# A change to a kernel

A Trainium2 kernel in raw Bass for eight cores. Each change is traced through the code before it is run; then its result is given, and at the end why.

## The inputs

From the reference program:

~~~python
kernel_name = 'mk_macaron_d1_jaxref_1024_bb3f45'
def setup_inputs(seed: int = 0):
    np.random.seed(seed)
    _w = jnp.asarray
    def _L0_attn_setup():
        import jax, jax.numpy as jnp
        import numpy as np
        B, S, E, H = (4, 4096, 1024, 16)
        D = E // H
        def _xavier(key, out_f, in_f):
            lim = float(np.sqrt(6.0 / (in_f + out_f)))
            return jax.random.uniform(key, (out_f, in_f), jnp.float32, -lim, lim)
        def _feature_map(t):
            return jax.nn.elu(t) + 1.0
        key = jax.random.key(seed)
        ks = jax.random.split(key, 9)
        x = jax.random.normal(ks[0], (B, S, E), jnp.float32)
        Wq = _xavier(ks[1], E, E)
        Wk = _xavier(ks[2], E, E)
        Wv = _xavier(ks[3], E, E)
        Wo = _xavier(ks[4], E, E)
        bq = jnp.zeros((E,), jnp.float32)
        bk = jnp.zeros((E,), jnp.float32)
        bv = jnp.zeros((E,), jnp.float32)
        bo = jnp.zeros((E,), jnp.float32)
        return {'x': x, 'Wq': Wq, 'bq': bq, 'Wk': Wk, 'bk': bk, 'Wv': Wv, 'bv': bv, 'Wo': Wo, 'bo': bo}
    _L0_attn_in = _L0_attn_setup()
    def _L0_ffn_setup():
        import jax, jax.numpy as jnp
        import numpy as np
        DIM = 1024
        MOE_HID = 512
        SHARED_HID = 2048
        N_EXPERTS = 16
        TOP_K = 2
        NORM_TOPK_PROB = True
        key = jax.random.key(seed)
        ks = jax.random.split(key, 9)
        s = 0.02
        x = jax.random.normal(ks[0], (2, 1024, DIM), dtype=jnp.float32)
        Wg = jax.random.normal(ks[1], (N_EXPERTS, DIM), dtype=jnp.float32) * s
        We_gate = jax.random.normal(ks[2], (N_EXPERTS, MOE_HID, DIM), dtype=jnp.float32) * s
        We_up = jax.random.normal(ks[3], (N_EXPERTS, MOE_HID, DIM), dtype=jnp.float32) * s
        We_down = jax.random.normal(ks[4], (N_EXPERTS, DIM, MOE_HID), dtype=jnp.float32) * s
        Ws_gate = jax.random.normal(ks[5], (SHARED_HID, DIM), dtype=jnp.float32) * s
        Ws_up = jax.random.normal(ks[6], (SHARED_HID, DIM), dtype=jnp.float32) * s
        Ws_down = jax.random.normal(ks[7], (DIM, SHARED_HID), dtype=jnp.float32) * s
        Wsg = jax.random.normal(ks[8], (1, DIM), dtype=jnp.float32) * s
        return {'x': x, 'Wg': Wg, 'We_gate': We_gate, 'We_up': We_up, 'We_down': We_down, 'Ws_gate': Ws_gate, 'Ws_up': Ws_up, 'Ws_down': Ws_down, 'Wsg': Wsg}
    _L0_ffn_in = _L0_ffn_setup()
    _d = {
        "L0_attn_x": _L0_attn_in["x"],
        "L0_attn_Wq": _L0_attn_in["Wq"],
        "L0_attn_bq": _L0_attn_in["bq"],
        "L0_attn_Wk": _L0_attn_in["Wk"],
        "L0_attn_bk": _L0_attn_in["bk"],
        "L0_attn_Wv": _L0_attn_in["Wv"],
        "L0_attn_bv": _L0_attn_in["bv"],
        "L0_attn_Wo": _L0_attn_in["Wo"],
        "L0_attn_bo": _L0_attn_in["bo"],
        "L0_ffn_Wg": _L0_ffn_in["Wg"],
        "L0_ffn_We_gate": _L0_ffn_in["We_gate"],
        "L0_ffn_We_up": _L0_ffn_in["We_up"],
        "L0_ffn_We_down": _L0_ffn_in["We_down"],
        "L0_ffn_Ws_gate": _L0_ffn_in["Ws_gate"],
        "L0_ffn_Ws_up": _L0_ffn_in["Ws_up"],
        "L0_ffn_Ws_down": _L0_ffn_in["Ws_down"],
        "L0_ffn_Wsg": _L0_ffn_in["Wsg"],
    }
    _x0 = _d["L0_attn_x"]
    _d["L0_attn_x"] = jax.random.normal(jax.random.fold_in(jax.random.key(seed), 1), (8, 2048, 1024), dtype=_x0.dtype)
    del _x0
    return _d
~~~

## The kernel

This version passes the check below. Parts that the changes do not touch are left out, as marked.

~~~python
import numpy as np
from contextlib import ExitStack
import concourse.bass as bass
import concourse.mybir as mybir
from concourse.bass_utils import run_bass_kernel_spmd
F32 = mybir.dt.float32
BF16 = mybir.dt.bfloat16
I32 = mybir.dt.int32
AF = mybir.ActivationFunctionType
ALU = mybir.AluOpType
AX = mybir.AxisListType
D = 1024
T = 2048
KC = D // 128
NCH = T // 128
HID = 512
NEXP = 16
LN_EPS = 1e-5
Z_EPS = 1e-6
BIG = 3.0e38
LANES = 3
STEPS = 16
LSTEPS = (16, 16, 15)
NSLOT = 47
NBLK = 48
NYS = (24, 23)
NROW = NSLOT * 128
SKIP = 65536.0
# ... lines 29 to 36 stand in the diff
    step = p // LANES
    return (step, NSLOT - 1 - step, 16 + step)[p % LANES]
def build():
    nc = bass.Bass("TRN2", target_bir_lowering=False)
    x_in = nc.dram_tensor("x_in", [T, D], F32, kind="ExternalInput")
    Wq_d = nc.dram_tensor("Wq_d", [128, KC * D], F32, kind="ExternalInput")
    Wk_d = nc.dram_tensor("Wk_d", [128, KC * D], F32, kind="ExternalInput")
    Wv_d = nc.dram_tensor("Wv_d", [128, KC * D], F32, kind="ExternalInput")
    Wo_d = nc.dram_tensor("Wo_d", [128, KC * D], F32, kind="ExternalInput")
    bq_d = nc.dram_tensor("bq_d", [128, KC], F32, kind="ExternalInput")
    bk_d = nc.dram_tensor("bk_d", [1, D], F32, kind="ExternalInput")
    bv_d = nc.dram_tensor("bv_d", [1, D], F32, kind="ExternalInput")
    bo_d = nc.dram_tensor("bo_d", [1, D], F32, kind="ExternalInput")
    wg_d = nc.dram_tensor("wg_d", [128, KC * 17], F32, kind="ExternalInput")
    WgA = nc.dram_tensor("WgA", [NEXP * 128, 4096], F32, kind="ExternalInput")
    WuA = nc.dram_tensor("WuA", [NEXP * 128, 4096], F32, kind="ExternalInput")
    WdA = nc.dram_tensor("WdA", [NEXP * 128, 4096], F32, kind="ExternalInput")
    Ss_d = nc.dram_tensor("Ss_d", [16, 128, 2048], F32, kind="ExternalInput")
    Wsd_d = nc.dram_tensor("Wsd_d", [128, 16 * D], F32, kind="ExternalInput")
    out = nc.dram_tensor("out", [T, D], F32, kind="ExternalOutput")
    xn_d = nc.dram_tensor("xn_d", [T, D], BF16)
    y_d = nc.dram_tensor("y_d", [NROW, D], F32)
    x1_d = nc.dram_tensor("x1_d", [T, D], F32)
    x2_d = nc.dram_tensor("x2_d", [T, D], F32)
    R1 = 16512
    R2 = R1 + 65536
    W3 = R2 + 32768
    SS = W3 + 73728
    WK = SS + 16384
    def at(name, off, shape, dtype=F32):
        return nc.alloc_sbuf_tensor_at(name, shape, dtype, offset=off)
    hsh = at("hsh", R1, [128, 16, T], BF16)
    xnTa = at("xnTa", R1, [128, KC, T], BF16)
    xn_tok = at("xn_tok", R1 + 32768, [128, NCH, D], BF16)
# ... lines 71 to 85 left out
    Qf = [at(f"Qf{i}", W3 + 8192 * i, [128, KC, 512], BF16) for i in range(2)]
    x1r = [at(f"x1r{i}", off, [128, D]) for i, off in
           enumerate((W3 + 32768, W3 + 36864, W3 + 40960, W3 + 69632, WK + 12288, WK))]
    Mw = at("Mw", W3 + 49152, [128, KC, D], BF16)
    KVTbd = at("KVTbd", W3 + 65536, [128, KC, 128], BF16)
    esel = at("esel", W3 + 67584, [16, KC * 128], BF16)
    ss = [at(f"ss{i}", SS + 4096 * i, [128, 2048], BF16) for i in range(4)]
    wk = at("wk", SS, [128, KC, D], BF16)
    ysb = [at(f"ysb{i}", WK + 4096 * i, [128, D]) for i in range(2)]
    hT = at("hT", WK + 8192, [128, 512], BF16)
    ht = at("ht", WK + 9216, [128, 512], BF16)
    sg = at("sg", WK + 10240, [128, 512], BF16)
    xgT = at("xgT", WK + 11264, [128, KC, 128], BF16)
    xg = [at(f"xg{i}", WK + 13312 + 2048 * i, [128, D], BF16) for i in range(3)]
    ssg = at("ssg", WK + 19456, [128, 512], BF16)
    iotaC = at("iotaC", WK + 20992, [128, 32])
    rL = at("rL", WK, [128, 17 * 16])
    rA = at("rA", WK + 1088, [128, 256])
    rB = at("rB", WK + 2112, [128, 256])
    oh1 = at("oh1", WK + 3136, [128, 256])
    oh2 = at("oh2", WK + 4160, [128, 256])
    rM = at("rM", WK + 5184, [128, 272], BF16)
    rk = at("rk", WK + 5728, [128, 272])
    rT = at("rT", WK + 6816, [128, 256])
    cmp = at("cmp", WK + 7840, [128, 768])
    m1 = at("m1", WK + 10912, [128, 16])
    m2 = at("m2", WK + 10976, [128, 16])
    mx = at("mx", WK + 11040, [128, 16])
    nb = at("nb", WK + 11104, [128, 16])
    be = at("be", WK + 11168, [128, 16])
    bs = at("bs", WK + 11232, [128, 16])
    eb = at("eb", WK + 11296, [128, 48])
    same = at("same", WK + 11488, [128, 48])
    posf = at("posf", WK + 11680, [128, 32])
# ... lines 120 to 125 stand in the diff
    iotaR = at("iotaR", W3 + 66560, [128, 128])
    xg3 = at("xg3", WK + 13312, [128, 3 * D], BF16)
    xn1 = [at(f"xn1_{i}", WK + 2048 * i, [128, D], BF16) for i in range(2)]
    kshi = at("kshi", WK, [128, D], BF16)
    kslo = at("kslo", WK + 2048, [128, D], BF16)
    kt = [at(f"kt{i}", WK + 4096 + 2048 * i, [128, 512]) for i in range(2)]
    kr = [at(f"kr{i}", WK + 8192 + 1024 * i, [128, 512], BF16) for i in range(2)]
    ke = [at(f"ke{i}", WK + 10240 + 1024 * i, [128, 512], BF16) for i in range(2)]
    Ksb = [at(f"Ksb{i}", WK + 12288 + 2048 * i, [128, D], BF16) for i in range(2)]
    Vsb = [at(f"Vsb{i}", WK + 16384 + 2048 * i, [128, D], BF16) for i in range(2)]
    dsb = at("dsb", WK + 16384, [16, 512])
    rbf = at("rbf", WK + 18432, [16, 512], BF16)
    ksmat = at("ksmat", WK + 19456, [128, KC, 16], BF16)
    CO = WK + 21504
    identb = at("identb", CO, [128, 128], BF16)
    trib = at("trib", CO + 256, [128, 128], BF16)
    onesb = at("onesb", CO + 512, [128, 128], BF16)
    wg = at("wg", CO + 768, [128, KC, 17], BF16)
    posi = at("posi", CO + 1056, [128, 32], I32)
    idx = at("idx", CO + 1184, [128, 48], I32)
    iotaD = at("iotaD", CO + 1376, [128, 16])
    iotaJ = at("iotaJ", CO + 1440, [128, 16])
    iotaB = at("iotaB", CO + 1504, [128, 48])
    iotaP = at("iotaP", CO + 1696, [128, 1])
    mhalf = at("mhalf", CO + 1728, [128, 1])
    dl = at("dl", CO + 1760, [128, 16])
    l16 = at("l16", CO + 1824, [128, 16])
    ex = at("ex", CO + 1888, [128, 32])
    ex1 = at("ex1", CO + 2016, [128, 32])
    sc = at("sc", CO + 2144, [128, 32])
    s2c = at("s2c", CO + 2272, [128, 16])
    mv = at("mv", CO + 2336, [128, NCH, 2])
    ve = at("ve", CO + 2464, [128, NCH])
    rs = at("rs", CO + 2528, [128, NCH])
# ... lines 160 to 163 left out
    with ExitStack() as ctx:
# ... lines 165 to 173 left out
        d_ss, d_gt, d_up, d_dn = sems("d_ss", 4), sems("d_gt", 3), sems("d_up", 3), sems("d_dn", 3)
# ... lines 175 to 177 left out
        d_xst, d_x1r, d_x2s, d_out = sems("d_xst", 3), sems("d_x1r", 6), sems("d_x2s", 6), sems("d_out", 3)
        d_xg, d_ys = sems("d_xg", 3), sems("d_ys", 2)
        s_c, s_nbq, s_es, s_z0 = sem("s_c"), sem("s_nbq"), sem("s_es"), sem("s_z0")
        s_bn, s_mv, s_ve, s_rs = sem("s_bn"), sem("s_mv"), sem("s_ve"), sem("s_rs")
        s_nx, s_xt, s_xe = sem("s_nx"), sem("s_xt"), sem("s_xe")
        s_lg, s_rt, s_rk = sem("s_lg"), sem("s_rt"), sem("s_rk")
        s_xz = sem("s_xz")
        s_ir, s_bh, s_tk = sem("s_ir"), sem("s_bh"), sem("s_tk")
        s_bx, s_bxe, s_g, s_u, s_sl = sem("s_bx"), sem("s_bxe"), sem("s_g"), sem("s_u"), sem("s_sl")
        s_h, s_ht, s_hte, s_d = sem("s_h"), sem("s_ht"), sem("s_hte"), sem("s_d")
        s_y0, s_y1 = sem("s_y0"), sem("s_y1")
        s_sg, s_su, s_ssl, s_hs, s_sd = sem("s_sg"), sem("s_su"), sem("s_ssl"), sem("s_hs"), sem("s_sd")
        s_ex, s_scr, s_xa, s_xb, s_x1 = sem("s_ex"), sem("s_scr"), sem("s_xa"), sem("s_xb"), sem("s_x1")
        s_k, s_kt, s_kr, s_kn, s_ke, s_kf = sem("s_k"), sem("s_kt"), sem("s_kr"), sem("s_kn"), sem("s_ke"), sem("s_kf")
        s_v, s_vv, s_kv, s_ka, s_khl = sem("s_v"), sem("s_vv"), sem("s_kv"), sem("s_ka"), sem("s_khl")
        s_ks, s_ksm, s_kvt, s_m, s_ma, s_md = sem("s_ks"), sem("s_ksm"), sem("s_kvt"), sem("s_m"), sem("s_ma"), sem("s_md")
        s_q, s_qr, s_qn, s_qe, s_qf = sem("s_q"), sem("s_qr"), sem("s_qn"), sem("s_qe"), sem("s_qf")
        s_den, s_da, s_rbf, s_r, s_qz = sem("s_den"), sem("s_da"), sem("s_rbf"), sem("s_r"), sem("s_qz")
        s_o, s_xo, s_x2 = sem("s_o"), sem("s_xo"), sem("s_x2")
        block = ctx.enter_context(nc.Block())
        def wait(e, s, v):
            if v > 0:
                e.wait_ge(s, v)
        def half(ap, n):
            return ap[:, n * 512:(n + 1) * 512]
        def ch(c):
            return slice(c * 128, (c + 1) * 128)
        def over_e(tile, ncol, n):
            return bass.AP(tile, 0, [[tile.shape[1], 128], [1, ncol], [0, n]])
        def over_c(tile, n, ncol):
            return bass.AP(tile, 0, [[tile.shape[1], 128], [0, n], [1, ncol]])
        def v3(tile, a, b):
            return bass.AP(tile, 0, [[tile.shape[1], 128], [b, a], [1, b]])
        LNF = (0, 2)
# ... lines 212 to 218 stand in the diff
        def _(e):
            def xt(n, c):
                i = n * 16 + c
                src = xn1[c % 2] if n == 1 else xn_tok[:, c, :]
                e.wait_ge(s_nx, i + 1)
                wait(e, s_xe, i)
                if n == 0 and c == 0:
                    e.wait_ge(s_c, 9)
                if n == 1 and c == 0:
                    e.wait_ge(s_bxe, NSLOT)
                for kc in range(KC):
                    m = e.transpose(xtb[:, ch(kc)], src[:, ch(kc)], identb[:, :])
                m.then_inc(s_xt, 1)
            def lg(f, c):
                e.wait_ge(s_xe, LNF[f] * 16 + c + 1)
                if c == 0 and f == 0:
                    e.wait_ge(d_wg, 16)
                if c == 0 and f == 1:
                    e.wait_ge(s_kvt, 2)
                for kc in range(KC):
                    m = e.matmul(pb[3][:, c * 17:c * 17 + 17], xnT[:, kc, ch(c)], wg[:, kc, :],
# ... lines 240 to 246 stand in the diff
                for c in range(NCH):
                    m = e.matmul(bass.AP(pb[4], (c + 1) * 16, [[512, 128], [16, 16 - c], [1, 16]]), onesb[:, :],
                                 bass.AP(rM, c * 16, [[272, 128], [0, 16 - c], [1, 16]]),
# ... lines 250 to 256 stand in the diff
                m.then_inc(s_tk, 1)
            def shared(f, s):
                u = f * 64 + s
                j, t = SUNIT[s]
                e.wait_ge(d_ss[j % 4], 16 * (f * 4 + j // 4 + 1))
                wait(e, s_ssl, u)
                if u == 64:
                    e.wait_ge(s_da, 4)
                    e.wait_ge(s_qz, 32)
                for kc in range(KC):
                    m = e.matmul(pb[6][:, :], ss[j % 4][:, ch(kc)], xnT[:, kc, t * 512:(t + 1) * 512],
                                 start=(kc == 0), stop=(kc == KC - 1))
                m.then_inc(s_sg, 1)
                wait(e, s_hs, u)
                for kc in range(KC):
                    m = e.matmul(pb[7][:, :], ss[j % 4][:, ch(8 + kc)], xnT[:, kc, t * 512:(t + 1) * 512],
                                 start=(kc == 0), stop=(kc == KC - 1))
                m.then_inc(s_su, 1)
            def bxt(f, p):
                g = f * NSLOT + p
                e.wait_ge(d_xg[p % 3], 16 * (f * LSTEPS[p % 3] + p // 3 + 1))
                wait(e, s_bxe, g)
                if p == 0:
                    e.wait_ge(s_xe, LNF[f] * 16 + 16)
                for kc in range(KC):
                    m = e.transpose(xtb[:, ch(kc)], xg[p % 3][:, ch(kc)], identb[:, :])
                m.then_inc(s_bx, 1)
            def gate_up(f, p):
                g = f * NSLOT + p
                l, step = p % LANES, p // LANES
                e.wait_ge(s_bxe, g + 1)
                e.wait_ge(d_gt[l], landed(f, l, step))
                wait(e, s_sl, g)
                if f and p == 0:
                    e.wait_ge(s_qn, 32)
                for kc in range(KC):
                    m = e.matmul(pb[0][:, :], xgT[:, kc, :], half(wgt[l], kc),
                                 start=(kc == 0), stop=(kc == KC - 1))
                m.then_inc(s_g, 1)
                e.wait_ge(d_up[l], landed(f, l, step))
                wait(e, s_h, g)
                for kc in range(KC):
                    m = e.matmul(pb[1][:, :], xgT[:, kc, :], half(wup[l], kc),
                                 start=(kc == 0), stop=(kc == KC - 1))
                m.then_inc(s_u, 1)
            def down(f, p):
                g = f * NSLOT + p
                l, step = p % LANES, p // LANES
# ... lines 305 to 311 stand in the diff
                        wait(e, s_y1, g)
                    for hc in range(4):
                        m = e.matmul(pb[4 + n][:, :], hT[:, ch(hc)],
                                     wdn[l][:, hc * 1024 + n * 512:hc * 1024 + n * 512 + 512],
                                     start=(hc == 0), stop=(hc == 3))
                    m.then_inc(s_d, 1)
            def hid_t(f, p):
                g = f * NSLOT + p
# ... lines 320 to 326 stand in the diff
            def blocks(f):
                for s in range(S_ROUTE[f] + 2, S_ROUTE[f] + 4):
                    shared(f, s)
                row_list(f)
                for s in range(S_ROUTE[f] + 4, S_PRE[f]):
                    shared(f, s)
                bxt(f, 0)
                for p in range(NSLOT):
                    gate_up(f, p)
                    if p + 1 < NSLOT:
                        bxt(f, p + 1)
                    if p >= 1:
                        down(f, p - 1)
                    hid_t(f, p)
                    for s in range(s_first(f, p), s_first(f, p + 1)):
                        shared(f, s)
                    if p == NSLOT - 1:
                        sh_down(f, 0)
                down(f, NSLOT - 1)
            def sh_down(f, c):
                b = sd_bank(f, c)
                if c == 0:
                    e.wait_ge(d_wsd, 64 * (f + 1))
                    e.wait_ge(s_hs, 64 * (f + 1))
                elif c == 1:
                    e.wait_ge(s_sl, NSLOT * (f + 1))
                    e.wait_ge(s_h, NSLOT * (f + 1))
                elif c == 2:
                    e.wait_ge(s_y0, NSLOT * (f + 1))
                    e.wait_ge(s_y1, NSLOT * (f + 1))
                else:
                    e.wait_ge(s_x1, 2 * c if f == 0 else 32 + 2 * (c - 2))
                for n in range(2):
# ... lines 360 to 555 left out
        def _(e):
# ... lines 557 to 570 left out
            def blocks(f):
                for s in range(S_ROUTE[f] + 2, S_PRE[f]):
                    s_silu(f, s)
                e.wait_ge(s_rt, NRT * (f + 1))
# ... lines 575 to 656 left out
        def _(e):
# ... lines 658 to 670 left out
            def norm(n, c, src):
# ... lines 672 to 684 left out
                e.tensor_scalar(dst, src[:, :], mv[:, c, 0:1], rs[:, c:c + 1],
                                op0=ALU.subtract, op1=ALU.mult).then_inc(s_nx, 1)
# ... lines 687 to 696 left out
            def route(f):
                b = f * NRT
                e.wait_ge(s_lg, f * 16 + 16)
                if f == 1:
# ... lines 701 to 713 left out
                    for l in range(LANES):
                        e.wait_ge(d_gt[l], landed(0, l, LSTEPS[l] - 1))
                        e.wait_ge(d_up[l], landed(0, l, LSTEPS[l] - 1))
                        e.wait_ge(d_dn[l], landed(0, l, LSTEPS[l] - 1))
# ... lines 718 to 724 left out
                e.tensor_reduce(m1[:, :], L3, axis=AX.X, op=ALU.max).then_inc(s_rt, 1)
                e.wait_ge(s_rt, b + 3)
                e.tensor_tensor(v3(rA, 16, 16), L3, over_e(m1, 16, 16), op=ALU.is_equal).then_inc(s_rt, 1)
                e.wait_ge(s_rt, b + 4)
                e.tensor_tensor(v3(rB, 16, 16), v3(rA, 16, 16), over_c(iotaD, 16, 16),
                                op=ALU.mult).then_inc(s_rt, 1)
                e.wait_ge(s_rt, b + 5)
                e.tensor_reduce(mx[:, :], v3(rB, 16, 16), axis=AX.X, op=ALU.max).then_inc(s_rt, 1)
                e.wait_ge(s_rt, b + 6)
                e.tensor_tensor(v3(oh1, 16, 16), v3(rB, 16, 16), over_e(mx, 16, 16),
                                op=ALU.is_equal).then_inc(s_rt, 1)
                e.wait_ge(s_rt, b + 7)
                e.scalar_tensor_tensor(v3(rA, 16, 16), v3(oh1, 16, 16), -BIG, L3,
                                       op0=ALU.mult, op1=ALU.add).then_inc(s_rt, 1)
                s_mul(f, S_ROUTE[f])
                e.wait_ge(s_rt, b + 8)
                e.tensor_reduce(m2[:, :], v3(rA, 16, 16), axis=AX.X, op=ALU.max).then_inc(s_rt, 1)
                e.wait_ge(s_rt, b + 9)
                e.tensor_tensor(v3(rB, 16, 16), v3(rA, 16, 16), over_e(m2, 16, 16),
                                op=ALU.is_equal).then_inc(s_rt, 1)
                e.wait_ge(s_rt, b + 10)
                e.tensor_tensor(v3(rT, 16, 16), v3(rB, 16, 16), over_c(iotaD, 16, 16),
                                op=ALU.mult).then_inc(s_rt, 1)
                e.wait_ge(s_rt, b + 11)
                e.tensor_reduce(mx[:, :], v3(rT, 16, 16), axis=AX.X, op=ALU.max).then_inc(s_rt, 1)
                e.wait_ge(s_rt, b + 12)
                e.tensor_tensor(v3(oh2, 16, 16), v3(rT, 16, 16), over_e(mx, 16, 16),
                                op=ALU.is_equal).then_inc(s_rt, 1)
                e.memset(rM[:, 256:272], 0.0).then_inc(s_rt, 1)
                e.wait_ge(s_rt, b + 13)
                e.tensor_tensor(rM[:, 0:256], oh1[:, :], oh2[:, :], op=ALU.add).then_inc(s_rt, 1)
                e.tensor_tensor(dl[:, :], m2[:, :], m1[:, :], op=ALU.subtract).then_inc(s_rt, 1)
                s_mul(f, S_ROUTE[f] + 1)
                e.wait_ge(s_rk, f + 1)
                e.tensor_copy(rk[:, :], pb[4][:, 0:272]).then_inc(s_rt, 1)
                e.wait_ge(s_rt, b + 17)
                e.tensor_tensor(v3(cmp, 16, 16), bass.AP(rk, 256, [[272, 128], [1, 16], [0, 16]]),
                                over_c(iotaJ, 16, 16), op=ALU.is_gt).then_inc(s_rt, 1)
                e.wait_ge(s_rt, b + 18)
                e.tensor_reduce(nb[:, :], v3(cmp, 16, 16), axis=AX.X, op=ALU.add).then_inc(s_rt, 1)
                e.wait_ge(s_rt, b + 19)
                e.tensor_tensor_scan(be[:, :], nb[:, :], nb[:, :], 0.0, op0=ALU.add,
# ... lines 767 to 830 stand in the diff
                    s_mul(f, s)
                e.wait_ge(s_rt, NRT * (f + 1))
                for p in range(NSLOT + 1):
                    g = f * NSLOT + p
                    if p < NSLOT:
                        e.wait_ge(s_sl, g + 1)
                        e.wait_ge(s_u, g + 1)
                        wait(e, s_ht, g)
                        e.tensor_mul(ht[:, :], sg[:, :], pb[1][:, :]).then_inc(s_h, 1)
                    if p >= 1:
                        e.wait_ge(s_d, 2 * (g - 1) + 2)
                        wait(e, d_ys[(p - 1) % 2], 16 * (f * NYS[(p - 1) % 2] + (p - 1) // 2))
                        e.tensor_copy(half(ysb[(p - 1) % 2], 1), pb[5][:, :]).then_inc(s_y1, 1)
                    if p < NSLOT:
                        e.wait_ge(s_ht, g + 1)
                        wait(e, s_d, 2 * g)
                        e.tensor_copy(hT[:, :], htb[:, 0:512]).then_inc(s_hte, 1)
                        for s in range(s_first(f, p), s_first(f, p + 1)):
                            s_mul(f, s)
            def scores(f):
                b = 8 * f
                e.wait_ge(s_ex, 2 * f + 2)
                if f:
                    e.wait_ge(s_x1, 32)
                e.tensor_scalar(ex1[:, :], ex[:, :], 1.0, None, op0=ALU.add).then_inc(s_scr, 1)
                e.wait_ge(s_scr, b + 1)
                e.reciprocal(ex1[:, :], ex1[:, :]).then_inc(s_scr, 1)
                e.wait_ge(s_scr, b + 2)
                e.tensor_scalar(sc[:, :], ex1[:, :], 0.5, None, op0=ALU.mult).then_inc(s_scr, 1)
                e.wait_ge(s_scr, b + 3)
                e.tensor_tensor(s2c[:, :], sc[:, 0:16], ex[:, 0:16], op=ALU.mult).then_inc(s_scr, 5)
                e.wait_ge(s_scr, b + 8)
            def combine_routed(f, c):
# ... lines 864 to 866 left out
                e.scalar_tensor_tensor(xin[c % 3][:, :], yg[y % 3][:, :], sc[:, c:c + 1], xin[c % 3][:, :],
                                       op0=ALU.mult, op1=ALU.add).then_inc(s_xa, 1)
                e.wait_ge(s_xa, f * 16 + c + 1)
                e.wait_ge(d_yg[(y + 1) % 3], 16 * ((y + 1) // 3 + 1))
                e.scalar_tensor_tensor(xin[c % 3][:, :], yg[(y + 1) % 3][:, :], s2c[:, c:c + 1], xin[c % 3][:, :],
                                       op0=ALU.mult, op1=ALU.add).then_inc(s_xb, 1)
            def combine_shared(f, c):
                bank = sd_bank(f, c)
                e.wait_ge(s_xb, f * 16 + c + 1)
                for n in range(2):
                    e.wait_ge(s_sd, f * 32 + 2 * c + n + 1)
                    e.scalar_tensor_tensor(half(xin[c % 3], n), pb[bank + n][:, :], sc[:, 16 + c:17 + c],
                                           half(xin[c % 3], n), op0=ALU.mult, op1=ALU.add).then_inc(s_x1, 1)
            def key_bias(c, n):
# ... lines 881 to 885 left out
                e.tensor_tensor(kt[n][:, :], pb[n][:, :], half(bkb, n), op=ALU.add).then_inc(s_kt, 1)
            def value_bias(c, n):
# ... lines 888 to 890 left out
                e.tensor_tensor(half(Vsb[c % 2], n), pb[6 + n][:, :], half(bvb, n), op=ALU.add).then_inc(s_vv, 1)
            def key_sum(c, n):
# ... lines 893 to 896 left out
                e.tensor_tensor(half(Ksb[c % 2], n), kr[n][:, :], ke[n][:, :], op=ALU.add).then_inc(s_kf, 1)
# ... lines 898 to 921 left out
            def query_sum(t, qc):
# ... lines 923 to 928 left out
                e.tensor_tensor(Qf[t % 2][:, qc, :], kr[q % 2][:, :], ke[q % 2][:, :],
                                op=ALU.add).then_inc(s_qf, 1)
            def recip(t):
# ... lines 932 to 935 left out
                e.tensor_scalar(dsb[:, :], pb[6][0:16, :], Z_EPS, None, op0=ALU.add).then_inc(s_da, 1)
# ... lines 937 to 940 left out
            def q_scale(t, k):
# ... lines 942 to 945 left out
                e.tensor_tensor(Qf[t % 2][:, k, :], Qf[t % 2][:, k, :], pb[7 - k % 2][:, :],
                                op=ALU.mult).then_inc(s_qz, 1)
            def resid(c, n):
                e.wait_ge(s_o, 2 * c + n + 1)
                e.wait_ge(s_xo, c + 1)
                e.tensor_tensor(half(x1r[c % 6], n), pb[4 + n][:, :], half(x1r[c % 6], n),
                                op=ALU.add).then_inc(s_x2, 1)
# ... lines 953 to 983 left out
            e.tensor_scalar(nbq[:, :], bq[:, :], -1.0, None, op0=ALU.mult).then_inc(s_nbq, 1)
# ... lines 985 to 1038 left out
        def _(e):
            last_row = e.to_reg(NEXP * 128 - 1)
            last_tok = e.to_reg(T - 1)
            def rstd(n, c):
# ... lines 1043 to 1046 left out
                e.tensor_scalar(ve[:, c:c + 1], mv[:, c, 1:2], LN_EPS, None, op0=ALU.add).then_inc(s_ve, 1)
# ... lines 1048 to 1059 left out
            def fetch(dst, table, b, s):
                e.indirect_dma_start(out=dst[:, :], out_offset=None, in_=table[:, :],
                                     in_offset=bass.IndirectOffsetOnAxis(ap=idx[:, b:b + 1], axis=0),
                                     bounds_check=last_row, oob_is_err=False).then_inc(s, 16)
            def load_gate(f, p):
                l = p % LANES
                if p >= LANES:
                    e.wait_ge(s_g, f * NSLOT + p - LANES + 1)
                fetch(wgt[l], WgA, blk(p), d_gt[l])
            def load_up(f, p):
                l = p % LANES
                if p >= LANES:
                    e.wait_ge(s_u, f * NSLOT + p - LANES + 1)
                fetch(wup[l], WuA, blk(p), d_up[l])
            def load_down(f, p):
                l = p % LANES
                if p >= LANES:
                    e.wait_ge(s_d, 2 * (f * NSLOT + p - LANES + 1))
                fetch(wdn[l], WdA, blk(p), d_dn[l])
            def rows_in(f, p):
                if p == 0:
                    e.wait_ge(s_xz, f + 1)
                if p >= LANES:
                    e.wait_ge(s_bx, f * NSLOT + p - LANES + 1)
                b = blk(p)
                e.indirect_dma_start(out=xg[p % 3][:, :], out_offset=None, in_=xn_d[:, :],
                                     in_offset=bass.IndirectOffsetOnAxis(ap=tok[:, b:b + 1], axis=0),
                                     bounds_check=last_tok, oob_is_err=False).then_inc(d_xg[p % 3], 16)
            def first_experts(part):
                if part == 0:
                    e.dma_start(wgt[0][:, :], WgA[0:128, :]).then_inc(d_gt[0], 16)
                    e.dma_start(wup[0][:, :], WuA[0:128, :]).then_inc(d_up[0], 16)
                if part == 1:
                    e.dma_start(wdn[0][:, :], WdA[0:128, :]).then_inc(d_dn[0], 16)
                    e.dma_start(wgt[1][:, :], WgA[1920:2048, :]).then_inc(d_gt[1], 16)
                if part == 2:
                    e.dma_start(wup[1][:, :], WuA[1920:2048, :]).then_inc(d_up[1], 16)
                    e.dma_start(wdn[1][:, :], WdA[1920:2048, :]).then_inc(d_dn[1], 16)
            def ss_after(f, lo, hi):
                for s in range(lo, hi):
                    j, t = SUNIT[s]
                    if t == 3 and j + 4 < 16:
                        load_ss(f, j + 4)
            def dispatch(f):
                if f == 1:
                    e.wait_ge(s_m, 16)
                    e.wait_ge(s_r, 32)
                    e.wait_ge(s_o, 32)
                    e.wait_ge(d_x2s[4], 32)
                else:
                    e.wait_ge(s_nx, 16)
# ... lines 1111 to 1122 stand in the diff
                e.wait_ge(d_gt[0], 16 * (f * 17 + 1))
                load_gate(f, 0)
                e.wait_ge(d_up[0], 16 * (f * 17 + 1))
# ... lines 1126 to 1131 stand in the diff
                ss_after(f, 14 if f == 0 else 0, min(16, S_PRE[f]))
                load_down(f, 2)
                ss_after(f, 16, S_PRE[f])
            def load_wsd(i):
                q = slice(i * 4096, i * 4096 + 4096)
                e.dma_start(wsd[:, q], Wsd_d[:, q]).then_inc(d_wsd, 16)
            def blocks(f):
                dispatch(f)
                sent = 0
                for p in range(NSLOT):
                    if p + LANES < NSLOT:
                        rows_in(f, p + LANES)
                        load_gate(f, p + LANES)
                        load_up(f, p + LANES)
                    if p >= 1 and p + LANES - 1 < NSLOT:
                        load_down(f, p + LANES - 1)
                    if p >= 1:
                        ss_after(f, s_first(f, p - 1), s_first(f, p))
                    if s_first(f, p) == 64 and sent < 4:
                        if sent == 0:
                            e.wait_ge(s_su, 64 * (f + 1))
                        load_wsd(sent)
                        sent += 1
                for q in range(sent, 4):
                    load_wsd(q)
                if f == 0:
                    e.dma_start(wk.rearrange("p k o -> p (k o)"), Wk_d[:, :]).then_inc(d_wk, 16)
            def gather(f, q):
                y = f * 32 + q
                c, k = q // 2, q % 2
                if q == 0:
                    e.wait_ge(s_d, 2 * NSLOT * (f + 1))
                    e.wait_ge(d_ys[0], 16 * NYS[0] * (f + 1))
                    e.wait_ge(d_ys[1], 16 * NYS[1] * (f + 1))
# ... lines 1166 to 1170 left out
                e.indirect_dma_start(out=yg[y % 3][:, :], out_offset=None, in_=y_d[:, :],
                                     in_offset=bass.IndirectOffsetOnAxis(ap=posi[:, i:i + 1], axis=0)
# ... lines 1173 to 1187 left out
            e.iota(iotaB[:, :], pattern=[[128, 48]], base=0, channel_multiplier=0,
# ... lines 1189 to 1204 left out
            def kacc(c):
# ... lines 1206 to 1208 left out
                else:
                    e.wait_ge(s_ka, c)
                    e.tensor_tensor(Kacc[:, :], Kacc[:, :], Ksb[c % 2][:, :], op=ALU.add).then_inc(s_ka, 1)
# ... lines 1212 to 1243 left out
            e.tensor_tensor(kslo[:, :], Kacc[:, :], kshi[:, :], op=ALU.subtract).then_inc(s_khl, 1)
# ... lines 1245 to 1248 left out
            def resid_bias(c):
                e.wait_ge(d_x1r[c % 6], 16 * (c // 6 + 1))
                e.tensor_tensor(x1r[c % 6][:, :], x1r[c % 6][:, :], bob[:, :], op=ALU.add).then_inc(s_xo, 1)
# ... lines 1252 to 1387 left out
def kernel(**inputs):
# ... lines 1389 to 1391 left out
    out = np.stack([np.asarray(r["out"]) for r in res.results], axis=0)
    return np.ascontiguousarray(out.astype(np.float32))
~~~

## The check

Each version is built for the chip and then run in the instruction-level simulator with its race detector on. The run must end, and the outputs must be finite and agree with the reference within bounds. A version can fail by a data race, a semaphore race, a deadlock, NaN or inf, wrong values, a read of memory that it has not written, or a refusal by the build. The simulator fills memory that was never written with NaN and refuses most reads of bytes that still belong to an earlier tile.

## Change 1, to the kernel above

~~~diff
--- before.py
+++ after.py
@@ -29,8 +29,8 @@
 SUNIT = [(s % 4, s // 4) if s < 16 else (s // 4, s % 4) for s in range(64)]
 S_ROUTE = (12, 3)
 S_PRE = (20, 13)
-S_SLOT = ([2] * 3 + [1] * 38 + [0] * 6, [2] * 8 + [1] * 35 + [0] * 4)
-NRT = 46
+S_SLOT = ([2] * 4 + [1] * 36 + [0] * 7, [2] * 11 + [1] * 29 + [0] * 7)
+R_LG, R_M, R_BE, R_ROW, NRT = 1, 16, 49, 52, 74
 def s_first(f, p):
     return S_PRE[f] + sum(S_SLOT[f][:p])
 def blk(p):
@@ -120,6 +120,13 @@
     rowf = at("rowf", WK + 11808, [128, 32])
     blkf = at("blkf", WK + 11936, [128, 32])
     blki = at("blki", WK + 12064, [128, 32], I32)
+    ta = at("ta", WK + 12192, [128, 16])
+    tb = at("tb", WK + 12256, [128, 16])
+    ca, cb, bm, am, s1, s2, a128, b128 = [at(nm, WK + 12320 + 4 * i, [128, 1]) for i, nm in
+                                          enumerate(("ca", "cb", "bm", "am", "s1", "s2", "a128", "b128"))]
+    t1 = at("t1", WK + 12416, [128, 32])
+    t2 = at("t2", WK + 12544, [128, 32])
+    beta = at("beta", WK + 12672, [128, 48])
     rowA = at("rowA", W3 + 49152, [128, 32, 128], BF16)
     blkB = at("blkB", W3 + 57344, [128, 32, 96], BF16)
     blkE = at("blkE", W3 + 63488, [128, 32, 48], BF16)
@@ -212,7 +219,7 @@
         def sd_bank(f, c):
             return (6, 0, 4)[min(c, 2) if f == 0 else c % 3]
         def landed(f, l, step):
-            if l == 0:
+            if l < 2:
                 return 16 * (f * 17 + step + 2)
             return 16 * (f * LSTEPS[l] + step + 1)
         @block.tensor
@@ -240,7 +247,7 @@
                                  start=(kc == 0), stop=(kc == KC - 1))
                 m.then_inc(s_lg, 1)
             def rank(f):
-                e.wait_ge(s_rt, f * NRT + 16)
+                e.wait_ge(s_rt, f * NRT + R_M)
                 if f == 1:
                     e.wait_ge(s_x2, 32)
                 e.matmul(pb[4][:, 0:272], trib[:, :], rM[:, :], start=True, stop=False)
@@ -250,7 +257,7 @@
                                  start=False, stop=(c == NCH - 1))
                 m.then_inc(s_rk, 1)
             def row_list(f):
-                e.wait_ge(s_rt, f * NRT + 33)
+                e.wait_ge(s_rt, f * NRT + R_ROW)
                 e.wait_ge(s_bh, f + 1)
                 for i in range(32):
                     m = e.matmul(pb[5][:, 0:96], rowA[:, i, :], blkB[:, i, :], start=(i == 0), stop=(i == 31))
@@ -305,7 +312,7 @@
                 e.wait_ge(s_hte, g + 1)
                 e.wait_ge(d_dn[l], landed(f, l, step))
                 if p == 0:
-                    e.wait_ge(s_rt, f * NRT + 46)
+                    e.wait_ge(s_rt, f * NRT + NRT)
                 wait(e, s_y0, g)
                 for n in range(2):
                     if n == 1:
@@ -320,7 +327,7 @@
                 e.wait_ge(s_h, g + 1)
                 wait(e, s_hte, g)
                 if p == 0:
-                    e.wait_ge(s_rt, f * NRT + 1)
+                    e.wait_ge(s_rt, f * NRT + R_LG)
                 for hc in range(4):
                     m = e.transpose(htb[:, ch(hc)], ht[:, ch(hc)], identb[:, :])
                 m.then_inc(s_ht, 1)
@@ -767,64 +774,113 @@
                                      op1=ALU.bypass).then_inc(s_rt, 1)
                 e.wait_ge(s_rt, b + 20)
                 e.tensor_tensor(bs[:, :], be[:, :], nb[:, :], op=ALU.subtract).then_inc(s_rt, 1)
+                e.scalar_tensor_tensor(ta[:, :], be[:, :], 16.0, be[:, :],
+                                       op0=ALU.is_le, op1=ALU.mult).then_inc(s_rt, 1)
+                e.tensor_scalar(bm[:, :], be[:, 15:16], -16.0, None, op0=ALU.add).then_inc(s_rt, 1)
                 e.wait_ge(s_rt, b + 21)
                 e.scalar_tensor_tensor(v3(rT, 16, 16), over_c(bs, 16, 16), 128.0,
                                        bass.AP(rk, 0, [[272, 128], [16, 16], [1, 16]]),
                                        op0=ALU.mult, op1=ALU.add).then_inc(s_rt, 1)
                 e.wait_ge(s_rt, b + 22)
+                e.tensor_reduce(ca[:, :], ta[:, :], axis=AX.X, op=ALU.max).then_inc(s_rt, 1)
+                e.wait_ge(s_rt, b + 23)
+                e.tensor_scalar(tb[:, :], be[:, :], bm[:, 0:1], 100.0, op0=ALU.is_lt, op1=ALU.mult).then_inc(s_rt, 1)
+                e.wait_ge(s_rt, b + 24)
                 e.tensor_tensor(rA[:, :], oh1[:, :], rT[:, :], op=ALU.mult).then_inc(s_rt, 1)
                 e.tensor_tensor(rB[:, :], oh2[:, :], rT[:, :], op=ALU.mult).then_inc(s_rt, 1)
-                e.wait_ge(s_rt, b + 23)
+                e.wait_ge(s_rt, b + 26)
+                e.tensor_tensor(tb[:, :], tb[:, :], be[:, :], op=ALU.add).then_inc(s_rt, 1)
+                e.wait_ge(s_rt, b + 27)
                 e.tensor_reduce(posf[:, 0:16], v3(rA, 16, 16), axis=AX.X, op=ALU.add).then_inc(s_rt, 1)
-                e.wait_ge(s_rt, b + 24)
+                e.wait_ge(s_rt, b + 29)
+                e.tensor_reduce(cb[:, :], tb[:, :], axis=AX.X, op=ALU.min).then_inc(s_rt, 1)
                 e.tensor_reduce(posf[:, 16:32], v3(rB, 16, 16), axis=AX.X, op=ALU.add).then_inc(s_rt, 1)
-                e.wait_ge(s_rt, b + 26)
+                e.wait_ge(s_rt, b + 31)
+                e.tensor_scalar(am[:, :], cb[:, :], -15.0, 16.0, op0=ALU.add, op1=ALU.min).then_inc(s_rt, 1)
+                e.wait_ge(s_rt, b + 32)
+                e.tensor_copy(posi[:, :], posf[:, :]).then_inc(s_rt, 1)
+                e.wait_ge(s_rt, b + 33)
+                e.tensor_tensor(ca[:, :], ca[:, :], am[:, :], op=ALU.max).then_inc(s_rt, 1)
+                e.wait_ge(s_rt, b + 34)
+                e.tensor_scalar(blki[:, :], posi[:, :], -128, None, op0=ALU.bitwise_and).then_inc(s_rt, 1)
+                e.wait_ge(s_rt, b + 35)
+                e.scalar_tensor_tensor(cb[:, :], ca[:, :], 15.0, cb[:, :], op0=ALU.add, op1=ALU.min).then_inc(s_rt, 1)
+                e.tensor_tensor(am[:, :], ca[:, :], be[:, 15:16], op=ALU.subtract).then_inc(s_rt, 1)
+                e.wait_ge(s_rt, b + 36)
+                e.tensor_copy(blkf[:, :], blki[:, :]).then_inc(s_rt, 1)
+                e.tensor_scalar(s1[:, :], ca[:, :], -128.0, 2048.0, op0=ALU.mult, op1=ALU.add).then_inc(s_rt, 1)
+                e.tensor_scalar(a128[:, :], ca[:, :], 128.0, None, op0=ALU.mult).then_inc(s_rt, 1)
+                e.wait_ge(s_rt, b + 37)
+                e.tensor_scalar(b128[:, :], cb[:, :], 128.0, None, op0=ALU.mult).then_inc(s_rt, 1)
+                e.wait_ge(s_rt, b + 38)
+                e.tensor_scalar(s2[:, :], am[:, :], 128.0, 3968.0, op0=ALU.mult, op1=ALU.add).then_inc(s_rt, 1)
+                e.wait_ge(s_rt, b + 39)
+                e.tensor_tensor(rowf[:, :], posf[:, :], blkf[:, :], op=ALU.subtract).then_inc(s_rt, 1)
+                e.wait_ge(s_rt, b + 41)
+                e.tensor_scalar(t1[:, :], blkf[:, :], a128[:, 0:1], s1[:, 0:1],
+                                op0=ALU.is_ge, op1=ALU.mult).then_inc(s_rt, 1)
+                e.wait_ge(s_rt, b + 43)
+                e.tensor_scalar(t2[:, :], blkf[:, :], b128[:, 0:1], s2[:, 0:1],
+                                op0=ALU.is_ge, op1=ALU.mult).then_inc(s_rt, 1)
                 s_mul(f, S_ROUTE[f] + 2)
-                e.tensor_copy(posi[:, :], posf[:, :]).then_inc(s_rt, 1)
-                e.wait_ge(s_rt, b + 27)
-                e.tensor_scalar(blki[:, :], posi[:, :], -128, None, op0=ALU.bitwise_and).then_inc(s_rt, 1)
-                e.wait_ge(s_rt, b + 28)
-                e.tensor_copy(blkf[:, :], blki[:, :]).then_inc(s_rt, 1)
-                e.wait_ge(s_rt, b + 29)
-                e.tensor_tensor(rowf[:, :], posf[:, :], blkf[:, :], op=ALU.subtract).then_inc(s_rt, 1)
-                e.wait_ge(s_rt, b + 30)
+                e.wait_ge(s_rt, b + 46)
+                e.tensor_tensor(t1[:, :], t1[:, :], t2[:, :], op=ALU.add).then_inc(s_rt, 1)
+                e.wait_ge(s_rt, b + 47)
+                e.tensor_tensor(blkf[:, :], blkf[:, :], t1[:, :], op=ALU.add).then_inc(s_rt, 1)
                 wait(e, s_tk, f)
                 wait(e, s_bh, f)
+                e.wait_ge(s_rt, b + 48)
                 e.tensor_tensor(blkE[:, :, :], over_c(iotaB, 32, 48), over_e(blkf, 32, 48),
                                 op=ALU.is_equal).then_inc(s_rt, 1)
-                e.wait_ge(s_rt, b + 31)
+                e.tensor_tensor(posf[:, :], rowf[:, :], blkf[:, :], op=ALU.add).then_inc(s_rt, 1)
+                e.wait_ge(s_rt, b + 49)
                 e.tensor_scalar(blkB[:, :, 0:48], blkE[:, :, :], iotaP[:, 0:1], None,
                                 op0=ALU.mult).then_inc(s_rt, 1)
                 e.wait_ge(s_ir, f + 1)
                 e.tensor_tensor(rowA[:, :, :], over_c(iotaR, 32, 128), over_e(rowf, 32, 128),
                                 op=ALU.is_equal).then_inc(s_rt, 1)
                 s_mul(f, S_ROUTE[f] + 3)
+                e.wait_ge(s_rt, b + 50)
+                e.tensor_copy(posi[:, :], posf[:, :]).then_inc(s_rt, 1)
+                e.tensor_scalar(ca[:, :], a128[:, :], -128.0, None, op0=ALU.add).then_inc(s_rt, 1)
+                e.tensor_scalar(s1[:, :], a128[:, :], -2048.0, None, op0=ALU.add).then_inc(s_rt, 1)
+                e.tensor_scalar(cb[:, :], b128[:, :], -128.0, None, op0=ALU.add).then_inc(s_rt, 1)
+                e.tensor_scalar(s2[:, :], be[:, 15:16], 128.0, -6016.0, op0=ALU.mult, op1=ALU.add).then_inc(s_rt, 1)
                 e.tensor_scalar(bs[:, :], be[:, :], 128.0, None, op0=ALU.mult).then_inc(s_rt, 1)
-                e.wait_ge(s_rt, b + 34)
-                e.tensor_tensor(v3(cmp, 48, 16), over_e(iotaB, 48, 16), over_c(bs, 48, 16),
+                e.wait_ge(s_rt, b + 54)
+                e.tensor_scalar(beta[:, 0:16], iotaB[:, 0:16], ca[:, 0:1], None, op0=ALU.min).then_inc(s_rt, 1)
+                e.wait_ge(s_rt, b + 56)
+                e.tensor_scalar(beta[:, 16:31], iotaB[:, 16:31], s1[:, 0:1], cb[:, 0:1], op0=ALU.add,
+                                op1=ALU.min).then_inc(s_rt, 1)
+                e.wait_ge(s_rt, b + 57)
+                e.tensor_scalar(beta[:, 31:48], iotaB[:, 31:48], s2[:, 0:1], b128[:, 0:1], op0=ALU.add,
+                                op1=ALU.max).then_inc(s_rt, 1)
+                e.wait_ge(s_rt, b + 61)
+                e.tensor_tensor(v3(cmp, 48, 16), over_e(beta, 48, 16), over_c(bs, 48, 16),
                                 op=ALU.is_ge).then_inc(s_rt, 1)
-                e.wait_ge(s_rt, b + 35)
+                e.wait_ge(s_rt, b + 62)
                 e.tensor_reduce(eb[:, :], v3(cmp, 48, 16), axis=AX.X, op=ALU.add).then_inc(s_rt, 1)
-                e.wait_ge(s_rt, b + 36)
+                e.wait_ge(s_rt, b + 63)
                 e.tensor_scalar_min(eb[:, :], eb[:, :], 15.0).then_inc(s_rt, 1)
-                e.wait_ge(s_rt, b + 37)
+                e.wait_ge(s_rt, b + 64)
                 e.tensor_tensor(same[:, 1:31], eb[:, 1:31], eb[:, 0:30], op=ALU.is_equal).then_inc(s_rt, 1)
+                e.tensor_tensor(same[:, 31:47], eb[:, 31:47], eb[:, 32:48], op=ALU.is_equal).then_inc(s_rt, 1)
                 e.tensor_scalar(same[:, 0:1], eb[:, 0:1], 0.0, None, op0=ALU.is_equal).then_inc(s_rt, 1)
-                e.tensor_tensor(same[:, 31:47], eb[:, 31:47], eb[:, 32:48], op=ALU.is_equal).then_inc(s_rt, 1)
-                e.wait_ge(s_rt, b + 38)
+                e.wait_ge(s_rt, b + 66)
+                e.tensor_scalar(same[:, 46:47], eb[:, 46:47], 15.0, None, op0=ALU.is_equal).then_inc(s_rt, 1)
                 e.memset(bass.AP(same, 16, [[48, 128], [31, 2]]), 0.0).then_inc(s_rt, 1)
-                e.wait_ge(s_rt, b + 41)
+                e.wait_ge(s_rt, b + 68)
                 e.tensor_scalar(eb[:, :], eb[:, :], 128.0, iotaP[:, 0:1], op0=ALU.mult,
                                 op1=ALU.add).then_inc(s_rt, 1)
-                e.wait_ge(s_rt, b + 42)
+                e.wait_ge(s_rt, b + 70)
                 e.scalar_tensor_tensor(eb[:, :], same[:, :], SKIP, eb[:, :], op0=ALU.mult,
                                        op1=ALU.add).then_inc(s_rt, 1)
-                e.wait_ge(s_rt, b + 43)
+                e.wait_ge(s_rt, b + 71)
                 e.tensor_copy(idx[:, :], eb[:, :]).then_inc(s_rt, 1)
                 e.wait_ge(s_tk, f + 1)
                 e.tensor_scalar(same[:, :], pb[5][:, 48:96], 128.0, float(T), op0=ALU.mult,
                                 op1=ALU.add).then_inc(s_rt, 1)
-                e.wait_ge(s_rt, b + 45)
+                e.wait_ge(s_rt, b + 73)
                 e.tensor_tensor(tok[:, :], same[:, :], pb[5][:, 0:48], op=ALU.add).then_inc(s_rt, 1)
             def blocks(f):
                 for s in range(S_ROUTE[f] + 4, S_PRE[f]):
@@ -1111,12 +1167,12 @@
                 e.memset(xg3[:, :], 0.0).then_inc(s_xz, 1)
                 e.iota(iotaR[:, :], pattern=[[1, 128]], base=0, channel_multiplier=0,
                        allow_small_or_imprecise_dtypes=True).then_inc(s_ir, 1)
-                e.wait_ge(s_rt, f * NRT + 31)
+                e.wait_ge(s_rt, f * NRT + R_BE)
                 e.tensor_tensor(blkB[:, :, 48:96], blkE[:, :, :], over_e(iotaC, 32, 48),
                                 op=ALU.mult).then_inc(s_bh, 1)
                 if f == 0:
                     ss_after(f, 0, 14)
-                e.wait_ge(s_rt, f * NRT + 46)
+                e.wait_ge(s_rt, f * NRT + NRT)
                 e.wait_ge(d_xn, 256 * (f + 1))
                 for p in range(LANES):
                     rows_in(f, p)
@@ -1126,6 +1182,12 @@
                 load_up(f, 0)
                 e.wait_ge(d_dn[0], 16 * (f * 17 + 1))
                 load_down(f, 0)
+                e.wait_ge(d_gt[1], 16 * (f * 17 + 1))
+                load_gate(f, 1)
+                e.wait_ge(d_up[1], 16 * (f * 17 + 1))
+                load_up(f, 1)
+                e.wait_ge(d_dn[1], 16 * (f * 17 + 1))
+                load_down(f, 1)
                 e.wait_ge(s_bh, f + 1)
                 load_gate(f, 2)
                 load_up(f, 2)
~~~

### Trace

1. The hunks, in order.
- `S_SLOT` gets new counts; `R_LG, R_M, R_BE, R_ROW, NRT` become 1, 16, 49, 52, 74.
- New SBUF tiles `ta` to `beta` sit at WK+12192 to WK+12864.
- `landed` counts lane 1 like lane 0, at 17 transfers per pass.
- `rank`, `row_list`, `down` and `hid_t` use the new `s_rt` constants.
- `route` maps sorted blocks to slots and numbers its increments afresh.
- `dispatch` uses `R_BE` and `NRT`, and fetches lane 1's first weights after its preload.

2. `S_SLOT`. Pass 0 has 4+36+7 = 47 entries summing to 8+36 = 44, and 20+44 = 64. Pass 1 has 11+29+7 = 47 entries summing to 22+29 = 51, and 13+51 = 64. `s_first` reaches 64 at p=40 in both, so seven trips remain for four `load_wsd` calls. At p=40 the Pool queue waits on `s_su` 64(f+1), which PE reaches in slot 39. Its weights and rows were issued by Pool trip 36. Unit s=4j+3 triggers `load_ss` for j+4, needed 13 units later, which at two a slot is over six slots. Pool trip p needs PE only through `down(p-1)` in slot p. No cycle appears.

3. The `s_rt` count. `wait_ge(s_rt, b + 3)` follows `m1`, so `m1` is 3. Then come `rA` 4, `rB` 5, `mx` 6, `oh1` 7, `rA` 8, `m2` 9, `rB` 10, `rT` 11, `mx` 12, `oh2` 13, memset 14, `rM` 15, `dl` 16, `rk` 17, `cmp` 18, `nb` 19, `be` 20. `R_M` = 16 covers `rM`.

4. New part: `bs` 21, `ta` 22, `bm` 23, `rT` 24, `ca` 25, `tb` 26, `rA` 27, `rB` 28, `tb` 29, `posf` low 30, `cb` 31, `posf` high 32, `am` 33, `posi` 34, `ca` 35, `blki` 36, `cb` 37, `am` 38, `blkf` 39, `s1` 40, `a128` 41, `b128` 42, `s2` 43, `rowf` 44, `t1` 45, `t2` 46, `t1` 47, `blkf` 48, `blkE` 49, `posf` 50, `blkB` 51, `rowA` 52. `R_BE` and `R_ROW` agree.

5. Does each read wait for its writer? The Vector page states that the pipeline drain alone does not make same-engine read-after-write safe, so each was matched. `rT` waits 21 for `bs`; `ca` waits 22 for `ta`; `tb` waits 23 for `bm`; `rA` waits 24; `tb` waits 26; `cb` waits 29, which also covers `rB` 28 for high `posf`. `am` waits 31, `posi` 32, `ca` 33, `blki` 34, `cb` 35, `blkf` 36, `b128` 37, `s2` 38, `rowf` 39. `t1` waits 41, covering `s1` 40 and `a128` 41. `t2` waits 43. The sums wait 46 and 47; `blkE` waits 48. All match.

6. The tail: `posi` 53, `ca` 54, `s1` 55, `cb` 56, `s2` 57, `bs` 58, `beta` 59, 60, 61, `cmp` 62, `eb` 63, 64, `same` 65, 66, 67, column 46 68, memset 69, `eb` 70, 71, `idx` 72, `same` 73, `tok` 74. `beta` reads wait 54, 56 and 57; `cmp` waits 61. Rewriting `same[:, 46:47]` waits 66, after the ranged write. The memset hits columns 16 and 47; column 16 came from 65. `eb` 70 waits 68, after the last comparison. `eb` 71 waits 70, past the memset. `NRT` = 74 is the last. Rewrites of `ca`, `s1`, `cb`, `s2` come after wait 50, past readers 35 to 46.

7. Mapping. Let n = `be[15]`; 4096 assignments over 16 experts give 32 ≤ n ≤ 47. `ca` is the largest expert end ≤ 16, `cb` the smallest end ≥ n-16. Raising `ca` to min(`cb`-15, 16) and capping `cb` at `ca`+15 keeps the middle range ≤ 15. With the cap at 31, n-31 ≤ 16. Since `cb` ≥ 16 ≥ `ca`, the ranges are ordered. Block `ca` gains 2048-128`ca`, landing on slot 16. Blocks past `cb` gain 6016-128n in all, so n-1 lands on slot 46. The highest row is 46*128+127 = 6015, below `NROW` 6016.

8. `beta` inverts this: slots 0–15 use min(s, `ca`-1), 16–30 min(s-16+`ca`, `cb`-1), 31–47 max(s+n-47, `cb`). `iotaB` has `pattern=[[128, 48]]`, so the units agree. `eb` counts ends ≤ block, which is the expert. For an empty tail, slot 46 gives block n, `eb` 16, clipped to 15, which is the preloaded expert.

9. Lane 1. `blk(1)` is 46, going down to 31 at p=46. `same[:, 31:47]` compares with the slot above, the one loaded before in that lane. Slot 46 is compared with 15, and `first_experts` loads `WgA[1920:2048, :]`, expert 15. If it differs, the new `load_gate(f, 1)` fetches after `wait_ge(d_gt[1], 16 * (f * 17 + 1))`, so the preload has landed first. One preload plus 16 fetches make 17; step 0 needs 32 at f=0, step 15 needs 272, and f=1 starts at 16*18 for the preload. Lane 2 keeps 15. The queue counts close.

10. PE and Pool crossings. PE issues the shared units S_ROUTE+2 and +3 before `row_list`; the Vector engine does `s_mul` +2 before count 47 and +3 after 52. The second half of unit +3 needs only `s_hs` through +2. `row_list` needs 52 and `s_bh`, and `s_bh` needs 49. The wait on `s_tk` comes after 72. No cycle.

11. Memory of the new tiles. They end at WK+12864, before `xg3` at WK+13312. They overlap `xgT` (WK+11264 to 13312), which is filled only from rows fetched after `NRT`, as with `posf`. They also overlap `x1r[4]`, at WK+12288 for 4096 bytes: `tb`'s last 32 bytes, the scalars, `t1`, `t2` and `beta`. `blki` ended at 12192, so earlier route tiles missed it.

12. Does something order chunk 10's store from `x1r[4]` before `tb` at count 26 in pass 1? Pool waits `d_x2s[4], 32` in `dispatch(1)`, but Vector meets Pool's `s_ir` only before `rowA`, later. `route`'s `if f == 1:` block holds waits in lines 701 to 713, which are left out. `rL` to `oh1` overlap `x1r[5]`, so store waits belong there; whether slot 4 is among them is not visible. This stays open.

13. Operands: new scalars are `[128, 1]` fp32 at partition 0, everything is in SBUF, and `tok` still takes one PSUM input per instruction. Nothing illegal was met.

14. Weighing: counts, mapping and lane totals all agree. The riskiest new access is the write of `tb` and its neighbours over `x1r[4]` in pass 1; its closing line can only lie in the omitted block, so a data race is the possible fault. No printed line shows a certain failure, and the forecast is a pass with that reservation.

Verdict before the run: it passes the check (chance of passing: 64 in 100).

### Result

The version was refused by the build.

~~~text
AssertionError: SBUF tensor cb_127 offset=217252 not aligned to 32
  line 1452, in kernel: nc = build()
  line 125, in build: ca, cb, bm, am, s1, s2, a128, b128 = [at(nm, WK + 12320 + 4 * i, [128, 1]) for i, nm in
  line 67, in at: return nc.alloc_sbuf_tensor_at(name, shape, dtype, offset=off)
~~~

## Trying a fix

The message says that tensor `cb` has offset 217252, which is not a multiple of 32. `WK` is 16512 + 65536 + 32768 + 73728 + 16384 = 204928, so `WK + 12320` is 217248, a multiple of 32. The stride `4 * i` then puts `cb` and six others off alignment. Eight scalars at stride 32 need 256 bytes, but only 96 lie before `t1`. The repair takes the gap from `beta`'s end, WK+12864, to `xg3` at WK+13312, and no other tile moves. `ta`, `tb`, `t1`, `t2` and `beta` are already aligned. Step 12 left the store from `x1r[4]` open against `tb` and `bm`. The moved scalars stay inside that buffer, so the Vector queue gets the wait that `dispatch(1)` already makes, placed before `bm`.

~~~diff
--- before.py
+++ after.py
@@ -123,5 +123,5 @@
     ta = at("ta", WK + 12192, [128, 16])
     tb = at("tb", WK + 12256, [128, 16])
-    ca, cb, bm, am, s1, s2, a128, b128 = [at(nm, WK + 12320 + 4 * i, [128, 1]) for i, nm in
+    ca, cb, bm, am, s1, s2, a128, b128 = [at(nm, WK + 12864 + 32 * i, [128, 1]) for i, nm in
                                           enumerate(("ca", "cb", "bm", "am", "s1", "s2", "a128", "b128"))]
     t1 = at("t1", WK + 12416, [128, 32])
@@ -777,4 +777,5 @@
                 e.scalar_tensor_tensor(ta[:, :], be[:, :], 16.0, be[:, :],
                                        op0=ALU.is_le, op1=ALU.mult).then_inc(s_rt, 1)
+                wait(e, d_x2s[4], 32 * f)
                 e.tensor_scalar(bm[:, :], be[:, 15:16], -16.0, None, op0=ALU.add).then_inc(s_rt, 1)
                 e.wait_ge(s_rt, b + 21)
~~~

The scalars now start at WK+12864 to WK+13088 in steps of 32 and end at WK+13092, below `xg3`. They still share bytes only with `xgT` and `x1r[4]` among the printed tiles. The wait changes no count, and Pool needs the same value before `s_ir`, so a deadlock is unlikely. The remaining risk is a fault that the refusal hid, in the new `s_rt` numbering, the slot mapping or a left-out line with an old count. A pass is more likely than not. Chance of passing: 77 in 100.

The patched version passed the check.

The run confirms that the start addresses were the fault: the patch cures it, and the change stays whole. It does not show that the added wait on `d_x2s[4]` is needed; that rests on left-out lines of the Vector queue, 701 to 713 and 718 to 724 among them, and the wait may hold Vector at `bm` without need. "only with `xgT` and `x1r[4]`" is false: `Ksb[0]` lies there too. Moving `t1`, `t2` and `beta` up would also serve. Nothing ran on a chip.

## Why change 1 failed

The rule comes from the message: a tensor placed with `alloc_sbuf_tensor_at` as `at` calls it here must start at a multiple of 32 bytes. Before the change, every printed offset kept it. The SBUF page of the Trainium skill asks only for element alignment, four bytes for fp32, which the refused address meets. The builder's rule is stricter.

On a chip. The build refuses this version, so no program exists and nothing reaches a chip.

The trace in hindsight. Step 13 is false, and the forecast of step 14 rests on it. Step 11 states nothing false but left a test out: it added up where the new tiles end and what they overlap, but never formed a start address. Step 13 concluded "Nothing illegal was met" from partition, dtype and memory alone, assuming that any free byte offset can hold a tile.

The printed code gave a warning: `iotaP` at `CO + 1696` and `mhalf` at `CO + 1728` are also `[128, 1]` fp32 tiles and stand 32 bytes apart, and every other printed offset is a multiple of 32. A stride of `4 * i` is the only one that breaks this.

The recounted `s_rt` numbers, slot sums, lane totals and tile ends are correct. Three other statements that do not bear on the refusal are wrong. In step 2, slot 39 also runs `bxt(f, 40)`, whose rows Pool issues in trip 37, not 36. Also in step 2, the distance of 13 units fails for units 12 to 14 in both passes, and units 13 and 14 of pass 1 fall in the slots: `SUNIT[13]` is (1, 3), so unit 13 triggers `load_ss` for j=5, first needed at unit 20. In step 14, "can only lie in the omitted block" is too strong, since left-out lines 718 to 724 also stand in `route` before these writes. Step 12 asks only about `tb` at count 26, though `bm` at count 23 and `ca` at count 25 are written over `x1r[4]` earlier.

The patched version puts a wait on `d_x2s[4]` before `bm`, so its run does not tell whether the left-out lines already ordered those writes after the store.

To carry over. When a change places SBUF tensors at hand-computed offsets with `alloc_sbuf_tensor_at`, compute each start address, including every trip of a comprehension, and test it against the builder's 32-byte multiple as well as against overlap.
